# A change to a kernel

A Trainium2 kernel in raw Bass. Each change is traced through the code before it is run; then its result is given, and at the end why.

## The inputs

From the reference program:

~~~python
kernel_name = 'mk_recurrent_d1_jaxref_r4_4041e5'
~~~

The reference program's inputs, by name, type and shape:

~~~text
L0_attn_x: float32 [8, 512, 256]
L0_attn_Wq: float32 [256, 1024]
L0_attn_Wk: float32 [256, 1024]
L0_attn_Wv: float32 [256, 1024]
L0_attn_Wg: float32 [256, 1024]
L0_attn_Wo: float32 [1024, 256]
L0_attn_bw: float32 [256, 16]
L0_attn_bb: float32 [16]
L0_attn_gkw: float32 [256, 16]
L0_attn_gkb: float32 [16]
L0_attn_qcw: float32 [1024, 1, 4]
L0_attn_qcb: float32 [1024]
L0_attn_kcw: float32 [1024, 1, 4]
L0_attn_kcb: float32 [1024]
L0_attn_vcw: float32 [1024, 1, 4]
L0_attn_vcb: float32 [1024]
L0_attn_A_log: float32 [16]
L0_attn_D_param: float32 [16]
L0_attn_dt_bias: float32 [16]
L0_attn_onorm_w: float32 [64]
L0_ffn_wqkv: float32 [2, 256, 1536]
L0_ffn_q_scale: float32 [2, 64]
L0_ffn_k_scale: float32 [2, 64]
L0_ffn_wo: float32 [2, 512, 256]
L0_ffn_ln_g: float32 [2, 256]
L0_ffn_ln_b: float32 [2, 256]
L0_ffn_w1: float32 [2, 256, 1364]
L0_ffn_b1: float32 [2, 1364]
L0_ffn_w2: float32 [2, 682, 256]
L0_ffn_b2: float32 [2, 256]
~~~

## The kernel

This version passes the check below. Parts that the changes do not touch are left out, as marked.

~~~python
import numpy as np
import concourse.bass as bass
from concourse import mybir
from contextlib import ExitStack
F32 = mybir.dt.float32
ALU = mybir.AluOpType
ACT = mybir.ActivationFunctionType
AX = mybir.AxisListType
B, T, D = 8, 512, 256
P = 128
NT = T // P
KC = D // P
LAYERS, FH, DH = 2, 8, 64
# ... lines 14 to 24 left out
def ffn_phase(nc, ctx, io, scratch):
# ... lines 26 to 77 left out
    ps = ctx.enter_context(nc.psum_tensor("f_ps", [P, 8, 512], F32))
# ... lines 79 to 139 left out
    def flat(t):
        return t[(slice(None),) * len(t.shape)]
    @block.sync
    def _(sp):
# ... lines 144 to 146 left out
        for dst, src in loads[::-1]:
            sp.dma_start(flat(dst), src).then_inc(loaded, 16)
# ... lines 149 to 205 left out
    def _(act):
# ... lines 207 to 223 left out
        with act.Fori(0, B) as b:
            for l in range(LAYERS):
# ... lines 226 to 240 left out
                for n, (part, w) in enumerate(TURN):
# ... lines 242 to 249 left out
                    dst = (qT, kT)[part]
                    nc.scalar.activation(dst[:, :, w * P:(w + 1) * P],
# ... lines 252 to 291 left out
    def _(dve):
# ... lines 293 to 302 left out
        for rows, ms in ((slice(0, P), slice(0, HM - 1)), (slice(0, HROWS[HM - 1]), slice(HM - 1, HM))):
# ... lines 304 to 324 left out
        with dve.Fori(0, B) as b:
            for l in range(LAYERS):
# ... lines 327 to 444 left out
                dst = xT[:, :, 1:T + 1] if l < LAYERS - 1 else xo
                for c in range(KC):
# ... lines 447 to 449 left out
                    nc.vector.scalar_tensor_tensor(out=dst[:, c, :], in0=ps[:, 4 + c, :],
# ... lines 451 to 454 left out
    def _(pe):
        pe.wait_ge(loaded, 1 + LOADED)
        mm = nc.tensor.matmul
        def shifted(c, t0, t1):
            return xT[:, c, 1 - c + t0:1 - c + t1]
        for l in range(LAYERS):
            for k in range(2):
                for m in range(HM):
                    r, col = HROWS[m], (l * 2 + k) * HM + m
                    for c in range(KC):
                        last = mm(ps[:r, 7, col:col + 1], w1[:, l, c, k * HID + m * P:k * HID + m * P + r],
# ... lines 466 to 474 left out
        with pe.Fori(0, B) as b:
            for l in range(LAYERS):
# ... lines 477 to 480 left out
                def project_v(w):
# ... lines 482 to 485 left out
                    for c in range(KC):
                        last = mm(ps[:, 6 + w % 2, :], shifted(c, w * P, (w + 1) * P),
                                  wqkv[:, l, c, 2 * INNER:3 * INNER], start=c == 0, stop=c == KC - 1)
                    last.then_inc(v_ps, 1)
                for n in range(2 * NT):
# ... lines 491 to 494 left out
                    for c in range(KC):
                        last = mm(ps[:, n % 4, :], shifted(c, w * P, (w + 1) * P),
# ... lines 497 to 513 left out
                def scores(u):
# ... lines 515 to 522 left out
                    for j in range(2):
                        rows = slice(j * DH, (j + 1) * DH)
                        last = mm(ps[:, 2 * (u % 2) + j, k0:2 * P], qT[rows, a, w * P:(w + 1) * P],
# ... lines 526 to 536 left out
                def weigh_v(u):
# ... lines 538 to 544 left out
                    for j in range(2):
                        h = 2 * a + j
                        for k in range(k0, 2):
                            last = mm(ps[:, 6, h * DH:(h + 1) * DH], pT[:, u % 2, 2 * j + k, :],
# ... lines 549 to 562 left out
                for _ in range(WARM):
                    mm(ps[:, 4, :], ident[:, :], wqkv[:, l, 0, 0:512], start=True, stop=True)
# ... lines 565 to 572 left out
                    if u % PAIRS == 0 and u > 0:
                        transpose_o(u // PAIRS - 1)
                transpose_o(NT - 1)
                pe.wait_ge(oT_rdy, 1 + it * NT + NT)
                pe.wait_ge(sm_rdy, 1 + it * NT * FH + NT * FH)
                for c in range(KC):
                    for a in range(PAIRS):
                        last = mm(ps[:, c, :], wo[:, l, a, c * P:(c + 1) * P], oT[:, a, :], start=a == 0, stop=a == PAIRS - 1)
                    last.then_inc(wo_ps, 1)
                for c in range(KC):
                    pe.wait_ge(x1_rdy, 1 + it * KC + c + 1)
                    last = mm(ps[:, 2, :], mean_w[:, :], shifted(c, 0, T), start=c == 0, stop=c == KC - 1)
                last.then_inc(mean_ps, 1)
                def variance():
                    for c in range(KC):
                        pe.wait_ge(xsq_rdy, 1 + it * KC + c + 1)
                        last = mm(ps[:, 3, :], mean_w[:, :], xsq[:, c, :], start=c == 0, stop=c == KC - 1)
                    last.then_inc(var_ps, 1)
                pe.wait_ge(xc_rdy, 1 + it * KC + KC)
                pe.wait_ge(w1_rdy, 1 + 1 + LAYERS * KC)
                for m in range(HM):
                    r = HROWS[m]
                    if m >= 3:
                        pe.wait_ge(am_rdy, 1 + it * HM + m - 2)
                    for part in range(2):
                        for c in range(KC):
                            last = mm(ps[:r, UP_BANK[m % 3] + part, :],
                                      w1[:, l, c, part * HID + m * P:part * HID + m * P + r], xc[:, c, :],
                                      start=c == 0, stop=c == KC - 1)
                    last.then_inc(up_ps, 1)
                    if m == 0:
                        variance()
                if l == LAYERS - 1:
                    pe.wait_ge(std_rdy, 1 + it + 1)
                    transpose_xn(b + 1)
                pe.wait_ge(am_rdy, 1 + it * HM + 4)
                for c in range(KC):
                    for m in range(HM):
                        r = HROWS[m]
                        if c == 0:
                            pe.wait_ge(hh_rdy, 1 + it * HM + m + 1)
                        last = mm(ps[:, 4 + c, :], w2[:r, l, m, c * P:(c + 1) * P], hh[:r, m, :], start=m == 0, stop=m == HM - 1)
                    last.then_inc(dn_ps, 1)
def ffn_constants():
    i = np.arange(0, DH, 2, dtype=np.float32)
    inv = (1.0 / 10000.0 ** (i / DH)).astype(np.float32)
    t = np.arange(T, dtype=np.float32)
    fr = t[:, None] * inv[None, :]
    fr = np.concatenate([fr, fr], -1)
    base = (i + 0.4 * DH) / (1.4 * DH)
    power = (t - T // 2) / 64.0
    s = base[None, :] ** power[:, None]
    s = np.concatenate([s, s], -1)
    sign = np.where(np.arange(DH) < DH // 2, -1.0, 1.0)
    trig = np.stack([np.cos(fr) * s, np.sin(fr) * s * sign, np.cos(fr) / s, np.sin(fr) / s * sign], 1)
    trig = trig.astype(np.float32).reshape(NT, P, 4, DH).transpose(1, 0, 2, 3)
    ii, jj = np.arange(P)[:, None], np.arange(P)[None, :]
    mask = np.concatenate([np.where(jj < ii, NEG, 0.0), np.where(jj > ii, NEG, 0.0)], 1).astype(np.float32)
    return dict(trig=np.ascontiguousarray(trig), mask=mask, ident=np.eye(P, dtype=np.float32),
                mean_w=np.full((P, P), 1.0 / D, np.float32))
def ffn_layout(i):
    c = ffn_constants()
    g = lambda n: np.asarray(i["L0_ffn_" + n])
    chunks = lambda a: np.ascontiguousarray(a.reshape(LAYERS, -1, P, a.shape[-1]).transpose(2, 0, 1, 3))
    w2 = np.zeros((LAYERS, HM * P, D), np.float32)
    w2[:, :HID] = g("w2")
    b1 = np.zeros((LAYERS, 2, HM * P), np.float32)
    b1[:, :, :HID] = g("b1").reshape(LAYERS, 2, HID)
    vec = np.stack([g("ln_g"), g("ln_b"), g("b2")], 1)
    swap = lambda a: np.concatenate([a[:, DH // 2:], a[:, :DH // 2]], 1)
    sc = np.stack([g("q_scale"), swap(g("q_scale")), g("k_scale"), swap(g("k_scale"))], 1)
    c |= dict(x=np.asarray(i["L0_attn_x"]), wqkv=chunks(g("wqkv")), wo=chunks(g("wo")), w1=chunks(g("w1")),
              w2=chunks(w2), b1=np.ascontiguousarray(b1.reshape(LAYERS, 2, HM, P).transpose(3, 0, 1, 2)),
              vecs=np.ascontiguousarray(vec.reshape(LAYERS, 3, KC, P).transpose(3, 0, 1, 2)),
              scales=np.ascontiguousarray(np.broadcast_to(sc[None], (P, LAYERS, 4, DH))))
    return c
H, TAPS = 16, 4
GH = 4
GW = GH * DH
NG = H // GH
# ... lines 653 to 658 stand in the diff
BL = 16
NBL = P // BL
RMS_EPS = 1e-6
LOG_FLOOR = -200.0
def delta_phase(nc, ctx, io, scratch, out):
    def sb(name, shape):
        return ctx.enter_context(nc.sbuf_tensor("d_" + name, shape, F32))
    sems = []
    def sem(name):
        sems.append(ctx.enter_context(nc.semaphore("d_" + name)))
        return sems[-1]
    wqkv = sb("wqkv", [P, 3, KC, H * DH])
    wg = sb("wg", [P, KC, H * DH])
    wo = sb("wo", [P, H * DH // P, D])
    wgate = sb("wgate", [P, KC, 2 * H])
    cw = sb("cw", [P, 3, H * DH // P, TAPS + 1])
    rows = sb("rows", [P, 5, H])
    onw = sb("onw", [P, DH])
    rope = sb("rope", [P, NT, 2, 2, DH // 2])
    tri = sb("tri", [P, 4, P])
    mshift = sb("mshift", [P, P])
    m16 = sb("m16", [P, 2 * BL])
    ident = sb("ident", [P, P])
    INCL, EXCL, AFTER, ALL = range(4)
    xnT = sb("xnT", [P, KC, T])
    zg = sb("zg", [P, NT, 2 * H])
    eb = sb("eb", [P, NT, H])
    ab = sb("ab", [P, NT, H])
    sp1 = sb("sp1", [P, NT, H])
    expA = sb("expA", [P, H])
    la = sb("la", [P, NT, H])
    coef = sb("coef", [P, 6, NT, H])
    BETA, G_INCL, G_EXCL, G_AFTER, G_ALL, B_AFTER = range(6)
    acc = sb("acc", [P, 2, T])
    xc = sb("xc", [P, 3, CT, T])
    gsb = sb("gsb", [P, 2, NT, GW])
    m1 = sb("m1", [P, 2 * GW])
    m2 = sb("m2", [P, 2 * GW])
    qk = sb("qk", [P, 2, 2, GW])
    ss = sb("ss", [P, 2 * GH])
    rn = sb("rn", [P, 2 * GH])
    qkd = sb("qkd", [P, GH])
    sq = m1
    kbg = sb("kbg", [P, 2, GW])
    qg = sb("qg", [P, GW])
    kqT = sb("kqT", [P, GP, 2, P])
    kbT = sb("kbT", [P, GP, P])
    lm = sb("lm", [P, GH, P])
    ex = sb("ex", [P, GH, P])
    em = sb("em", [P, GH, P])
    LT = sb("LT", [P, NT, GH, P])
    AT = sb("AT", [P, 2, NT, GH, P])
    kgT = sb("kgT", [P, 2, NT, GP, P])
    qgT = sb("qgT", [P, 2, NT, GP, P])
    kl = sb("kl", [P, 2, NT, GW])
    v = sb("v", [P, 2, NT, GW])
    dq = sb("dq", [P, 2, NT, GH])
    gt = sb("gt", [P, 2, NT, GP])
    LB = sb("LB", [P, BL, BL])
    TB = sb("TB", [P, BL, BL])
    pb = sb("pb", [P, BL * BL])
    qkp = pb[:, 0:GW]
    T16 = sb("T16", [P, NQ, 2 * BL])
    R16 = sb("R16", [P, NQ, 2 * BL])
    Y16 = sb("Y16", [P, NQ, 2 * BL])
    T32 = kbg[:, :, :].rearrange("p k (q t) -> p (k q) t", t=32)
    R32, Y32 = R16, Y16
    T64 = sb("T64", [P, NQ, 64])
    Y64 = T64
    Rf = sb("Rf", [P, NQ, P])
    St = sb("St", [P, 2, GP, DH])
    Sg = sb("Sg", [P, GP, DH])
    rh = sb("rh", [P, GP, 2, DH])
    us = sb("us", [P, GH, DH])
    vq = sb("vq", [P, GP, 2, DH])
    ms = sb("ms", [P, NQ])
    ro = sb("ro", [P, NQ])
    on = sb("on", [P, NT, GW])
    oT = sb("oT", [P, H * DH // P, T])
    gate = sb("gate", [P, KC, T])
# ... lines 739 to 741 left out
    ps = ctx.enter_context(nc.psum_tensor("d_ps", [P, 8, 512], F32))
# ... lines 743 to 850 left out
    def flat(t):
        return t[(slice(None),) * len(t.shape)]
# ... lines 853 to 861 left out
    def _(sp):
        for x in sems:
            sp.sem_inc(x, 1)
        def inverse_io(i):
# ... lines 866 to 869 left out
            for r in range(4):
                q = slice(32 * r, 32 * r + 32)
# ... lines 872 to 897 left out
        for dst, src in loads[::-1]:
            sp.dma_start(flat(dst), src).then_inc(loaded, 16)
# ... lines 900 to 930 left out
    def _(pool):
# ... lines 932 to 939 left out
        def decay_rhs(i, s, bt, c):
            n = lambda k=1, m=1: i * NT * m + c * m + k
            hs = slice(s * GH, (s + 1) * GH)
# ... lines 943 to 961 left out
        def prepare_q(i, s, bt, c):
            n = lambda k=1, m=1: i * NT * m + c * m + k
            hs = slice(s * GH, (s + 1) * GH)
# ... lines 965 to 967 left out
        def prepare_k(i, s, bt, c):
            par = s % 2
            hs = slice(s * GH, (s + 1) * GH)
            tt(hd(kl[:, par, c, :]), hd(qk[:, c % 2, 1, :]), heads(coef[:, B_AFTER, c, hs]), ALU.mult).then_inc(kl_rdy, 1)
        def recur(i, s, bt, c):
            n = lambda k=1, m=1: i * NT * m + c * m + k
            par = s % 2
            if 0 < c < NT - 1:
                pool.wait_ge(st_rdy, 1 + val(i, NT - 1, c))
                pool.wait_ge(gt_rdy, 1 + 2 * n())
                tt(Sg[:, :, :], St[:, (c - 1) % 2, :, :], heads(gt[:, par, c, :], GP), ALU.mult).then_inc(sg_rdy, 1)
# ... lines 979 to 981 left out
            tt(vq[:, :, :, :].rearrange("p a j d -> p (a j) d"), hd(v[:, par, c, :]), heads(dq[:, par, c, :]), ALU.mult).then_inc(vq_rdy, 1)
# ... lines 983 to 1022 left out
    def _(act):
# ... lines 1024 to 1058 left out
        def intake(i, s, bt, c):
            n = lambda k=1, m=1: i * NT * m + c * m + k
            par = s % 2
            act.wait_ge(vin_ps, 1 + n())
            A(v[:, par, c, :], ps[:, V_BANK[c], 0:GW], ACT.Copy).then_inc(v_rdy, 1)
# ... lines 1064 to 1066 left out
            for j in range(2):
                r = slice(j * DH, (j + 1) * DH)
                A(gt[r, par, c, :], coef[r, G_ALL, c, s * GH:(s + 1) * GH].rearrange("p (a j) -> p a j", j=2)[:, :, j],
# ... lines 1070 to 1080 left out
        def prepare(i, s, bt, c, now):
            n = lambda k=1, m=1: i * NT * m + c * m + k
            par = s % 2
# ... lines 1084 to 1090 left out
            A(kgT[:, par, c, :, :].rearrange("p a t -> p (a t)"), ps[:, 4, GW:2 * GW], ACT.Copy).then_inc(kgT_rdy, 1)
            act.wait_ge(qg_ps, 1 + n())
            A(qgT[:, par, c, :, :].rearrange("p a t -> p (a t)"), ps[:, 5, 0:GW], ACT.Copy).then_inc(qgT_rdy, 1)
        def recur(i, s, bt, c):
# ... lines 1095 to 1097 left out
            A(flat(us).rearrange("p h d -> p (h d)"), ps[:, 2, 0:GW], ACT.Copy).then_inc(us_rdy, 1)
# ... lines 1099 to 1110 left out
        def merge32(i):
            act.wait_ge(y32_ps, 1 + i + 1)
            for r in range(2):
                q = slice(64 * r + 32, 64 * r + 64)
                A(Y32[q, :, :].rearrange("p q t -> p (q t)"), ps[q, 7, :], ACT.Copy).then_inc(y32_rdy, 1)
        def merge32_end(i):
            act.wait_ge(r32_ps, 1 + i + 1)
            for r in range(2):
                q = slice(64 * r, 64 * r + 32)
# ... lines 1120 to 1193 left out
    def _(dve):
        V = nc.vector
        V.memset(one_t[:, :], 1.0).then_inc(init0, 1)
        dve.wait_ge(loaded, 1 + LOADED)
        dve.wait_ge(init0, 1 + 2)
        def gates(nb):
# ... lines 1200 to 1203 left out
            V.tensor_tensor(z3, ps[:, 3, 0:2 * H * NT].rearrange("p (c h) -> p c h", c=NT),
# ... lines 1205 to 1207 left out
            V.tensor_tensor(zg[:, :, H:], zg[:, :, H:], rows[:, 2:3, :].to_broadcast([P, NT, H]), ALU.add).then_inc(zg_rdy, 1)
            dve.wait_ge(zg_rdy, 1 + 2 * nb + 2)
            dve.wait_ge(eb_rdy, 1 + nb + 1)
            V.tensor_scalar(eb[:, :, :], eb[:, :, :], 1.0, None, ALU.add).then_inc(gstep, 1)
            dve.wait_ge(gstep, 1 + nb * 4 + 1)
            V.reciprocal(coef[:, BETA, :, :], eb[:, :, :]).then_inc(gstep, 1)
            dve.wait_ge(sp_rdy, 1 + nb + 1)
            V.scalar_tensor_tensor(out=sp1[:, :, :], in0=zg[:, :, H:], scalar=0.0, in1=sp1[:, :, :],
                                   op0=ALU.max, op1=ALU.add).then_inc(gstep, 1)
            dve.wait_ge(gstep, 1 + nb * 4 + 3)
            V.scalar_tensor_tensor(out=sp1[:, :, :], in0=sp1[:, :, :], scalar=-1.0,
# ... lines 1219 to 1221 left out
            V.tensor_scalar(la[:, :, :], sp1[:, :, :], LOG_FLOOR, None, ALU.max).then_inc(la_rdy, 1)
            dve.wait_ge(sum_rdy, 1 + nb + 1)
            V.tensor_tensor(coef[:, B_AFTER, :, :], coef[:, BETA, :, :], coef[:, G_AFTER, :, :], ALU.mult).then_inc(coef_rdy, 1)
        def conv_items(i, s, ns):
            for n in ns:
# ... lines 1227 to 1229 left out
                for k in range(1, TAPS):
                    if k > 1:
                        dve.wait_ge(cv_mid, 1 + val(i, 12, 2 * n + k - 1))
                    V.scalar_tensor_tensor(out=a[:, k:], in0=ps[:, CV_BANK[n], 0:T - k],
                                           scalar=cw[:, X, s * CT + t, TAPS - 1 - k:TAPS - k], in1=a[:, k:],
                                           op0=ALU.mult, op1=ALU.add).then_inc(cv_mid if k < TAPS - 1 else cv_acc, 1)
        def intake(i, s, bt, c):
# ... lines 1237 to 1240 left out
            for e, m, name in ((0, m1, rot_rdy), (1, m2, rot_rdy)):
                V.tensor_tensor(m[:, :].rearrange("p (h a i) -> p h a i", h=2 * GH, a=2),
                                src[:, :, e:e + 1, :].to_broadcast([P, 2 * GH, 2, DH // 2]),
                                rope[:, c, e:e + 1, :, :].to_broadcast([P, 2 * GH, 2, DH // 2]), ALU.mult).then_inc(name, 1)
        def norms(i, s, bt, c):
# ... lines 1246 to 1248 left out
            V.tensor_reduce(ss[:, :], hd(sq[:, :], 2 * GH), AX.X, ALU.add).then_inc(ss_mid, 1)
            dve.wait_ge(ss_mid, 1 + n())
            V.tensor_scalar(ss[:, :], ss[:, :], RMS_EPS, None, ALU.add).then_inc(ss_rdy, 1)
        def scale_keys(i, s, bt, c):
# ... lines 1253 to 1255 left out
            for k, name in ((0, BETA), (1, G_INCL)):
                V.tensor_tensor(hd(kbg[:, k, :]), hd(qk[:, c % 2, 1, :]), heads(coef[:, name, c, s * GH:(s + 1) * GH]),
                                ALU.mult).then_inc(kbg_rdy, 1)
        def mask_decay(i, s, bt, c):
# ... lines 1260 to 1262 left out
            V.tensor_tensor(em[:, :, 1:], ex[:, :, 0:P - 1], mshift[:, 1:].rearrange("p (o t) -> p o t", o=1).to_broadcast([P, GH, P - 1]),
                            ALU.mult).then_inc(em_rdy, 1)
        def products(i, s, bt, c):
            n = lambda k=1, m=1: i * NT * m + c * m + k
            par = s % 2
            dve.wait_ge(kk_ps, 1 + n())
            dve.wait_ge(em_rdy, 1 + n())
            for j in range(2):
                bank = ps[:, 6 + j, :].rearrange("p (a k t) -> p a k t", a=GP, k=2)
                pick = lambda t: t.rearrange("p (a j) t -> p a j t", j=2)[:, :, j, :]
                V.tensor_tensor(pick(LT[:, c, :, :]), bank[:, :, 0, :], pick(ex[:, :, :]), ALU.mult).then_inc(lt_rdy, 1)
                V.tensor_tensor(pick(AT[:, par, c, :, :]), bank[:, :, 1, :], pick(em[:, :, :]), ALU.mult).then_inc(at_rdy, 1)
        def dot_qk(i, s, bt, c):
            n = lambda k=1, m=1: i * NT * m + c * m + k
            dve.wait_ge(qkn_rdy, 1 + n())
            V.tensor_tensor(qkp, qk[:, c % 2, 0, :], qk[:, c % 2, 1, :], ALU.mult).then_inc(qkd_mid, 1)
            dve.wait_ge(qkd_mid, 1 + 2 * n(0) + 1)
            V.tensor_reduce(qkd[:, :], hd(qkp), AX.X, ALU.add).then_inc(qkd_mid, 1)
            dve.wait_ge(qkd_mid, 1 + 2 * n())
            V.tensor_tensor(dq[:, s % 2, c, :], qkd[:, :], rows[:, 4, s * GH:(s + 1) * GH], ALU.mult).then_inc(dq_rdy, 1)
        def substitute(i):
            dve.wait_ge(lb_rd, 1 + i * 32 + 32)
            dve.wait_ge(tb_wr, 1 + i * 32)
            for t in range(1, BL):
                k = val(i, 2 * (BL - 1), 2 * t - 1)
                pv = pb[:, 0:t * t].rearrange("p (c j) -> p c j", c=t)
                V.tensor_tensor(pv, LB[:, 0:t, t:t + 1].rearrange("p j o -> p o j").to_broadcast([P, t, t]),
                                TB[:, 0:t, 0:t].rearrange("p j c -> p c j"), ALU.mult).then_inc(tbs, 1)
                dve.wait_ge(tbs, 1 + k)
                last = V.tensor_reduce(TB[:, t, 0:t], pv, AX.X, ALU.add, negate=True).then_inc(tbs, 1)
                dve.wait_ge(tbs, 1 + k + 1)
            V.memset(pb[:, 0:1], 0.0).then_inc(tb_step, 1)
        def merge16(i):
            dve.wait_ge(t16_rd, 1 + i * 64 + 64)
            V.transpose(flat(R16).rearrange("p q t -> p (q t)"), flat(T16).rearrange("p q t -> p (q t)")).then_inc(b16_rdy, 1)
            dve.wait_ge(b16_ps, 1 + 2 * i + 1)
            dve.wait_ge(r32_ps, 1 + i)
            dve.wait_ge(t32_ps, 1 + i)
            V.tensor_tensor(flat(Y16), ps[:, 4, :].rearrange("p (q t) -> p q t", q=NQ),
                            m16[:, :].rearrange("p (o t) -> p o t", o=1).to_broadcast([P, NQ, 32]), ALU.mult).then_inc(b16_rdy, 1)
        def merge16_end(i):
            dve.wait_ge(b16_ps, 1 + 2 * i + 2)
            V.tensor_tensor(flat(kbg).rearrange("p k n -> p (k n)"), flat(T16).rearrange("p q t -> p (q t)"), ps[:, 6, :],
                            ALU.subtract).then_inc(b32_rdy, 1)
            dve.wait_ge(b32_rdy, 1 + 2 * i + 1)
            V.transpose(flat(R32).rearrange("p q t -> p (q t)"), flat(kbg).rearrange("p k n -> p (k n)")).then_inc(b32_rdy, 1)
        def merge32(i):
            dve.wait_ge(b32_rdy, 1 + 2 * i + 2)
            dve.wait_ge(u_ps, 1 + i * NT)
            for r in range(4):
                q = slice(32 * r, 32 * r + 32)
                V.tensor_copy(Rf[q, :, q], R32[q, :, :]).then_inc(rf_a, 1)
            dve.wait_ge(y64_ps, 1 + i)
            for r in range(2):
                q = slice(32 * r, 32 * r + 32)
                V.tensor_copy(T64[q, :, q], T32[q, :, :]).then_inc(t64_rdy, 1)
        def merge32_end(i):
            dve.wait_ge(t32_ps, 1 + i + 1)
            V.tensor_scalar(T64[32:64, :, 0:32], ps[32:64, 0, :].rearrange("p (q t) -> p q t", q=NQ), -1.0, None,
                            ALU.mult).then_inc(t64_rdy, 1)
        def solve_rhs(i, s, bt, c):
            n = lambda k=1, m=1: i * NT * m + c * m + k
            par = s % 2
            if c > 0:
                dve.wait_ge(x_ps, 1 + val(i, NT - 1, c))
                dve.wait_ge(u_ps, 1 + n(0))
                dve.wait_ge(v_rdy, 1 + n())
                for j in range(2):
                    V.tensor_tensor(rh[:, :, j, :], v[:, par, c, :].rearrange("p (a j d) -> p a j d", a=GP, j=2)[:, :, j, :],
                                    ps[:, j, 0:GP * DH].rearrange("p (a d) -> p a d", a=GP), ALU.subtract).then_inc(rh_rdy, 1)
        def state(i, s, bt, c):
            if c < NT - 1:
                dve.wait_ge(s_ps, 1 + val(i, NT - 1, c + 1))
                dst = St[:, c % 2, :, :].rearrange("p a d -> p (a d)")
                src = ps[:, 2, GW:GW + GP * DH]
                if c == 0:
                    V.tensor_copy(dst, src).then_inc(st_rdy, 1)
                else:
                    dve.wait_ge(sg_rdy, 1 + val(i, NT - 2, c))
                    V.tensor_tensor(dst, flat(Sg).rearrange("p a d -> p (a d)"), src, ALU.add).then_inc(st_rdy, 1)
        def outputs(i, s, bt, c):
            n = lambda k=1, m=1: i * NT * m + c * m + k
            dve.wait_ge(o_ps, 1 + n())
            dve.wait_ge(vq_rdy, 1 + n())
            if c == 0:
                dve.wait_ge(oT_ps, 1 + 2 * i)
# ... lines 1349 to 1355 stand in the diff
            dve.wait_ge(ro_rdy, 1 + i)
            V.tensor_reduce(ms[:, :], hd(osq(s), NQ), AX.X, ALU.add).then_inc(ms_mid, 1)
            dve.wait_ge(ms_mid, 1 + i + 1)
            V.tensor_scalar(ms[:, :], ms[:, :], 1.0 / DH, RMS_EPS, ALU.mult, ALU.add).then_inc(ms_rdy, 1)
        def output(b):
            for m in range(KC):
                dve.wait_ge(wo_ps, 1 + b * KC + m + 1)
                if m == 0:
                    dve.wait_ge(gate_in, 1 + b * 16 + 16)
                    dve.wait_ge(zT_ps, 1 + b * 2)
                V.tensor_tensor(z[:, m, :], ps[:, m, :], gate[:, m, :], ALU.mult).then_inc(z_rdy, 1)
            dve.wait_ge(x_in, 1 + b * 16 + 16)
            for k in range(2):
                dve.wait_ge(zT_ps, 1 + b * 2 + k + 1)
                xv = xio[:, 2 * k:2 * k + 2, :].rearrange("p w n -> p (w n)")
                V.tensor_tensor(xv, xv, ps[:, 2 + k, :], ALU.add).then_inc(xo_rdy, 1)
        gates(0)
        conv_items(0, 0, range(6))
        def tiles(i, s, bt, now=None):
            for c in range(NT):
                if now and c > 0:
                    solve_rhs(*now, c - 1)
                scale_keys(i, s, bt, c)
                mask_decay(i, s, bt, c)
                if c + 1 < NT:
                    norms(i, s, bt, c + 1)
                dot_qk(i, s, bt, c)
                if now and c > 0:
                    state(*now, c - 1)
                    outputs(*now, c - 1)
                if c + 2 < NT:
                    intake(i, s, bt, c + 2)
                if now and c == 0:
                    dve.wait_ge(y64_ps, 1 + now[0] + 1)
                products(i, s, bt, c)
        intake(0, 0, 0, 0)
        norms(0, 0, 0, 0)
        intake(0, 0, 0, 1)
        tiles(0, 0, 0)
        conv_items(1, 1, range(0, 2))
        substitute(0)
        conv_items(1, 1, range(2, 4))
        dve.wait_ge(init1, 1 + 5)
        merge16(0)
        intake(1, 1, 0, 0)
        conv_items(1, 1, range(4, 6))
        merge16_end(0)
        merge32(0)
        norms(1, 1, 0, 0)
        merge32_end(0)
        intake(1, 1, 0, 1)
        with dve.Fori(0, B) as b:
            for s in range(NG):
                i = b * NG + s
                tiles(i + 1, (s + 1) % NG, b + (s + 1) // NG, (i, s, b))
                solve_rhs(i, s, b, NT - 1)
                conv_items(i + 2, (s + 2) % NG, range(0, 1))
                outputs(i, s, b, NT - 1)
                substitute(i + 1)
                mean_squares(i, s)
                if s == 2:
                    gates(b + 1)
                conv_items(i + 2, (s + 2) % NG, range(1, 2))
                conv_items(i + 2, (s + 2) % NG, range(2, 4))
                merge16(i + 1)
                intake(i + 2, (s + 2) % NG, b + (s + 2) // NG, 0)
                conv_items(i + 2, (s + 2) % NG, range(4, 6))
                merge16_end(i + 1)
                merge32(i + 1)
                norms(i + 2, (s + 2) % NG, b + (s + 2) // NG, 0)
                intake(i + 2, (s + 2) % NG, b + (s + 2) // NG, 1)
                merge32_end(i + 1)
                if s == NG - 1:
                    output(b)
    @block.tensor
    def _(pe):
        mm, tr = nc.tensor.matmul, nc.tensor.transpose
        def gates(nb):
            pe.wait_ge(xn_in, 1 + nb * 16 + 16)
            if not isinstance(nb, int):
# ... lines 1436 to 1438 left out
            for c in range(NT):
                for k in range(KC):
                    last = mm(ps[:, 3, c * 2 * H:(c + 1) * 2 * H], xnT[:, k, c * P:(c + 1) * P], wgate[:, k, :],
                              start=k == 0, stop=k == KC - 1)
            last.then_inc(zg_ps, 1)
        def gate_sums(nb):
            pe.wait_ge(la_rdy, 1 + nb + 1)
            for k in range(4):
                last = mm(ps[:, 2, k * NT * H:(k + 1) * NT * H], tri[:, k, :], la[:, :, :].rearrange("p c h -> p (c h)"),
                          start=True, stop=True)
            last.then_inc(sum_ps, 1)
        def g_proj(i, s, bt, cs):
            for c in cs:
# ... lines 1452 to 1461 left out
                for k in range(KC):
                    last = mm(ps[:, 2 + c % 2, 0:GW], xnT[:, k, c * P:(c + 1) * P], wg[:, k, s * GW:(s + 1) * GW],
                              start=k == 0, stop=k == KC - 1)
                last.then_inc(g_ps, 1)
        def conv(i, s, bt, ns):
            for n in ns:
# ... lines 1468 to 1478 left out
                for k in range(KC):
                    last = mm(ps[:, CV_BANK[n], :], wqkv[:, X, k, s * GW + t * P:s * GW + (t + 1) * P], xnT[:, k, :],
# ... lines 1481 to 1509 left out
        def decay_sums(i, s, bt, c):
# ... lines 1511 to 1517 left out
            mm(ps[:, 6, :], tri[:, AFTER, :], lm[:, :, :].rearrange("p h t -> p (h t)"), start=True, stop=True).then_inc(e_ps, 1)
        def keys_T(i, s, bt, c):
# ... lines 1520 to 1523 left out
            for t in range(GP):
# ... lines 1525 to 1529 left out
            for k in range(2):
                for t in range(GP):
                    last = tr(ps[:, 4, k * GW + t * P:k * GW + (t + 1) * P], kbg[:, k, t * P:(t + 1) * P], ident[:, :])
            last.then_inc(kb_ps, 1)
        def queries_T(i, s, bt, c):
# ... lines 1535 to 1537 left out
            for t in range(GP):
                last = tr(ps[:, 5, t * P:(t + 1) * P], qg[:, t * P:(t + 1) * P], ident[:, :])
            last.then_inc(qg_ps, 1)
        def products(i, s, bt, c):
            n = lambda k=1, m=1: i * NT * m + c * m + k
            pe.wait_ge(kqT_rdy, 1 + n())
            pe.wait_ge(kbT_rdy, 1 + n())
            pe.wait_ge(ex_rdy, 1 + n())
            for j in range(2):
                r = slice(j * DH, (j + 1) * DH)
                for a in range(GP):
                    last = mm(ps[:, 6 + j, a * 2 * P:(a + 1) * 2 * P], kbT[r, a, :],
                              kqT[r, a, :, :].rearrange("p k t -> p (k t)"), start=True, stop=True)
            last.then_inc(kk_ps, 1)
        LTq = LT[:, :, :, :].rearrange("p c h t -> p (c h) t")
        def merge16(i, s, bt):
            pe.wait_ge(t16_rd, 1 + i * 64 + 64)
            pe.wait_ge(cv_acc, 1 + val(i + 1, 6, 4))
            pe.sem_inc(passed, 1)
            for r in range(4):
                q = slice(32 * r, 32 * r + 32)
                for m in range(NQ):
                    last = mm(ps[q, 4, 32 * m:32 * m + 32], LTq[q, m, q], T16[q, m, :], start=True, stop=True)
            last.then_inc(b16_ps, 1)
            intake(i + 1, s, bt, 0)
            g_proj(i + 1, s, bt, range(2))
            pe.wait_ge(b16_rdy, 1 + 2 * i + 2)
            pe.sem_inc(passed, 1)
            for r in range(4):
                q = slice(32 * r, 32 * r + 32)
                for m in range(NQ):
                    last = mm(ps[q, 6, 32 * m:32 * m + 32], R16[q, m, :], Y16[q, m, :], start=True, stop=True)
            last.then_inc(b16_ps, 1)
            g_proj(i + 1, s, bt, range(2, NT))
        def merge32(i):
            pe.wait_ge(b32_rdy, 1 + 2 * i + 1)
            pe.sem_inc(passed, 1)
            for r in range(2):
                q1, q2 = slice(64 * r, 64 * r + 32), slice(64 * r + 32, 64 * r + 64)
                for m in range(NQ):
                    last = mm(ps[q2, 7, 32 * m:32 * m + 32], LTq[q1, m, q2], T32[q1, m, :], start=True, stop=True)
            last.then_inc(y32_ps, 1)
        def merge32_end(i):
            pe.wait_ge(y32_rdy, 1 + 2 * i + 2)
            pe.wait_ge(b32_rdy, 1 + 2 * i + 2)
            pe.sem_inc(passed, 1)
            for r in range(2):
                q1, q2 = slice(64 * r, 64 * r + 32), slice(64 * r + 32, 64 * r + 64)
                for m in range(NQ):
                    last = mm(ps[q1, 1, 32 * m:32 * m + 32], Y32[q2, m, :], R32[q2, m, :], start=True, stop=True)
            last.then_inc(r32_ps, 1)
            q2 = slice(32, 64)
            pe.wait_ge(v_rdy, 1 + val(i + 1, NT, 1))
            pe.sem_inc(passed, 1)
            for m in range(NQ):
                last = mm(ps[q2, 0, 32 * m:32 * m + 32], R32[q2, m, :], Y32[q2, m, :], start=True, stop=True)
            last.then_inc(t32_ps, 1)
        def merge64(i, s, bt):
            if s == 0:
                pe.wait_ge(z_rdy, 1 + KC * bt)
            pe.wait_ge(t64_rdy, 1 + 3 * i + 3)
            pe.wait_ge(rf_b, 1 + 2 * i + 2)
            pe.sem_inc(passed, 1)
            for m in range(NQ):
                last = mm(ps[64:, m // 8, 64 * (m % 8):64 * (m % 8) + 64], LTq[0:64, m, 64:], T64[0:64, m, :], start=True, stop=True)
            last.then_inc(y64_ps, 1)
        def merge64_end(i):
            pe.wait_ge(y64_rdy, 1 + 2 * i + 2)
            pe.wait_ge(rf_a, 1 + 4 * i + 4)
            pe.sem_inc(passed, 1)
            for m in range(NQ):
                last = mm(ps[0:64, m // 8, 64 * (m % 8):64 * (m % 8) + 64], Y64[64:, m, :], Rf[64:, m, 64:], start=True, stop=True)
            last.then_inc(r64_ps, 1)
        def carried(i, s, bt, c):
            n = lambda k=1, m=1: i * NT * m + c * m + k
            par = s % 2
            if c == 0:
                pe.wait_ge(rf_a, 1 + 4 * i + 4)
                pe.wait_ge(rf_b, 1 + 2 * i + 2)
                pe.wait_ge(rf_c, 1 + 2 * i + 2)
                pe.wait_ge(oT_rdy, 1 + CT * i)
                pe.wait_ge(kl_rdy, 1 + val(i, NT, NT))
                pe.wait_ge(v_rdy, 1 + val(i, NT, NT))
                pe.wait_ge(at_rdy, 1 + val(i, 2 * NT, 2 * NT))
                pe.wait_ge(xo_rdy, 1 + 2 * bt)
                pe.wait_ge(cv_acc, 1 + val(i + 1, 6, 6))
            pe.wait_ge(os_rdy, 1 + 2 * n(0))
            if c > 0:
                pe.wait_ge(st_rdy, 1 + val(i, NT - 1, c))
                for j in range(2):
                    r = slice(j * DH, (j + 1) * DH)
# ... lines 1629 to 1634 stand in the diff
                pe.wait_ge(rh_rdy, 1 + val(i, 2 * (NT - 1), 2 * c))
            for h in range(GH):
                rhs = rh[:, h // 2, h % 2, :] if c > 0 else v[:, par, c, h * DH:(h + 1) * DH]
                last = mm(ps[:, 2, h * DH:(h + 1) * DH], Rf[:, c * GH + h, :], rhs, start=True, stop=True)
            last.then_inc(u_ps, 1)
        def recur(i, s, bt, c):
            n = lambda k=1, m=1: i * NT * m + c * m + k
            par = s % 2
            pe.wait_ge(us_rdy, 1 + n())
            if c < NT - 1:
                for h in range(GH):
                    a, j = h // 2, h % 2
                    last = mm(ps[j * DH:(j + 1) * DH, 2, GW + a * DH:GW + (a + 1) * DH], kl[:, par, c, h * DH:(h + 1) * DH],
                              us[:, h, :], start=True, stop=True)
                last.then_inc(s_ps, 1)
# ... lines 1650 to 1660 stand in the diff
            pe.wait_ge(g_rdy, 1 + val(i + 2, NT, NT))
            for k in range(CT):
                for c in range(NT):
                    last = tr(ps[:, 2 + k, c * P:(c + 1) * P], on[:, c, k * P:(k + 1) * P], ident[:, :])
                last.then_inc(oT_ps, 1)
        def output(b, i):
            pe.wait_ge(rf_b, 1 + 2 * (i + 1) + 2)
            pe.wait_ge(t64_rdy, 1 + 3 * (i + 1) + 3)
            pe.wait_ge(oT_rdy, 1 + b * NG * CT + NG * CT)
            for m in range(KC):
                for k in range(H * DH // P):
                    last = mm(ps[:, m, :], wo[:, k, m * P:(m + 1) * P], oT[:, k, :], start=k == 0, stop=k == H * DH // P - 1)
                last.then_inc(wo_ps, 1)
            pe.wait_ge(z_rdy, 1 + b * KC + KC)
            for k in range(2):
                for w in range(2):
                    for m in range(KC):
                        last = tr(ps[:, 2 + k, w * D + m * P:w * D + (m + 1) * P], z[:, m, (2 * k + w) * P:(2 * k + w + 1) * P], ident[:, :])
                last.then_inc(zT_ps, 1)
        pe.wait_ge(loaded, 1 + LOADED)
        gates(0)
        gate_sums(0)
        conv(0, 0, 0, range(6))
        g_proj(0, 0, 0, range(NT))
        def tiles(i, s, bt, now=None):
            for c in range(NT):
                if now and c > 1:
                    carried(*now, c - 1)
                if c > 0:
                    decay_sums(i, s, bt, c)
                if now and c == 0:
                    merge64(*now)
                if now and c == 1:
                    carried(*now, 0)
                if now and c > 0:
                    solve(*now, c - 1)
                keys_T(i, s, bt, c)
                queries_T(i, s, bt, c)
                if c + 2 < NT:
                    intake(i, s, bt, c + 2)
                if now and c > 0:
                    recur(*now, c - 1)
                products(i, s, bt, c)
                if c + 1 < NT:
                    intake_v(i, s, bt, c + 1)
                if now and c == 0:
                    merge64_end(now[0])
        intake(0, 0, 0, 0)
        intake_v(0, 0, 0, 0)
        intake(0, 0, 0, 1)
        decay_sums(0, 0, 0, 0)
        tiles(0, 0, 0)
        conv(1, 1, 0, range(6))
        pe.wait_ge(init1, 1 + 5)
        merge16(0, 1, 0)
        merge32(0)
        intake_v(1, 1, 0, 0)
        intake(1, 1, 0, 1)
        decay_sums(1, 1, 0, 0)
        merge32_end(0)
        with pe.Fori(0, B) as b:
            for s in range(NG):
                i = b * NG + s
                tiles(i + 1, (s + 1) % NG, b + (s + 1) // NG, (i, s, b))
                carried(i, s, b, NT - 1)
                conv(i + 2, (s + 2) % NG, b + (s + 2) // NG, range(0, 1))
                solve(i, s, b, NT - 1)
                conv(i + 2, (s + 2) % NG, b + (s + 2) // NG, range(1, 2))
                recur(i, s, b, NT - 1)
                conv(i + 2, (s + 2) % NG, b + (s + 2) // NG, range(2, 6))
                if s == 2:
                    gates(b + 1)
                    gate_sums(b + 1)
                merge16(i + 1, (s + 2) % NG, b + (s + 2) // NG)
                merge32(i + 1)
                intake_v(i + 2, (s + 2) % NG, b + (s + 2) // NG, 0)
                intake(i + 2, (s + 2) % NG, b + (s + 2) // NG, 1)
                decay_sums(i + 2, (s + 2) % NG, b + (s + 2) // NG, 0)
                merge32_end(i + 1)
                out_heads(i, s)
# ... lines 1741 to 1786 left out
~~~

## The check

Each version is built for the chip and then run in the instruction-level simulator with its race detector on. The run must end, and the outputs must be finite and agree with the reference within bounds. A version can fail by a data race, a semaphore race, a deadlock, NaN or inf, wrong values, a read of memory that it has not written, or a refusal by the build. The simulator fills memory that was never written with NaN and refuses most reads of bytes that still belong to an earlier tile.

## Change 1, to the kernel above

~~~diff
--- before.py
+++ after.py
@@ -653,6 +653,7 @@
 GP = GH // 2
 CT = GW // P
 NQ = NT * GH
+O_COL = GP * DH
 CV_BANK = (4, 5, 6, 7, 0, 1)
 V_BANK = (0, 5, 5, 5)
 IN_BANK = (5, 4, 3, 3)
@@ -1349,7 +1350,7 @@
                 dve.wait_ge(zT_ps, 1 + 2 * bt)
             o4 = on[:, c, :].rearrange("p (a j d) -> p a j d", a=GP, j=2)
             for j in range(2):
-                V.tensor_tensor(o4[:, :, j, :], ps[:, j, 0:GP * DH].rearrange("p (a d) -> p a d", a=GP), vq[:, :, j, :],
+                V.tensor_tensor(o4[:, :, j, :], ps[:, j, O_COL:O_COL + GP * DH].rearrange("p (a d) -> p a d", a=GP), vq[:, :, j, :],
                                 ALU.add).then_inc(os_rdy, 1)
         def mean_squares(i, s):
             dve.wait_ge(osq_rdy, 1 + i + 1)
@@ -1629,6 +1630,11 @@
                     for a in range(GP):
                         last = mm(ps[:, j, a * DH:(a + 1) * DH], kgT[r, par, c, a, :], St[r, (c - 1) % 2, a, :], start=True, stop=True)
                 last.then_inc(x_ps, 1)
+                for a in range(GP):
+                    for j in range(2):
+                        r = slice(j * DH, (j + 1) * DH)
+                        mm(ps[:, j, O_COL + a * DH:O_COL + (a + 1) * DH], qgT[r, par, c, a, :], St[r, (c - 1) % 2, a, :],
+                           start=a == 0, stop=False, skip_group_check=True)
         def solve(i, s, bt, c):
             par = s % 2
             if c > 0:
@@ -1650,11 +1656,8 @@
             pe.wait_ge(v_rdy, 1 + val(i + 1, NT, 1))
             for h in range(GH):
                 a, j = h // 2, h % 2
-                r = slice(j * DH, (j + 1) * DH)
-                dst = ps[:, j, a * DH:(a + 1) * DH]
-                if c > 0:
-                    mm(dst, qgT[r, par, c, a, :], St[r, (c - 1) % 2, a, :], start=True, stop=False)
-                last = mm(dst, AT[:, par, c, h, :], us[:, h, :], start=c == 0, stop=True)
+                last = mm(ps[:, j, O_COL + a * DH:O_COL + (a + 1) * DH], AT[:, par, c, h, :], us[:, h, :], start=c == 0,
+                          stop=True, skip_group_check=True)
             last.then_inc(o_ps, 1)
         def out_heads(i, s):
             pe.wait_ge(og_rdy, 1 + i + 1)
~~~

### Trace

1. The hunks, in order.
- Hunk 1 adds `O_COL = GP * DH`. With `GH = 4`, `GP = 2` and `DH = 64`, it is 128.
- Hunk 2, VectorE `outputs`: the PSUM read moves from `ps[:, j, 0:128]` to `ps[:, j, 128:256]`, banks 0 and 1. `os_rdy` is unchanged.
- Hunk 3, TensorE `carried`, under `c > 0`: four new matmuls of `qgT` against `St` into `ps[:, j, O_COL + a*DH : ...]`, with `start=a == 0` and `stop=False`, placed after `last.then_inc(x_ps, 1)`. They increment no semaphore.
- Hunk 4, TensorE `recur`: the `qgT` matmul is removed, and the `AT` matmul moves to columns 128..255 with `start=c == 0`. `o_ps` is unchanged.

2. Shapes and operands. `qgT[r, par, c, a, :]` is [64, 128] and `St[r, (c - 1) % 2, a, :]` is [64, 64], both starting at partition `j * 64`. The output is [128, 64] fp32 and ends at column 256 of 512, inside one bank. The row half `j` also picks the bank, so the two row tiles never share a bank. No SBUF or PSUM space is added. The removed block held two local names and one matmul; no wait goes with it.

3. Is `St` ready at the new place? The printed `pe.wait_ge(st_rdy, 1 + val(i, NT - 1, c))` stands in `carried` ahead of the `kgT` matmuls, which read the same `St[r, (c - 1) % 2, a, :]`. That wait covers the new reads. The next overwrite of that slot is `state(c + 1)`, behind `s_ps` from a later matmul. The Trainium skill, page "TensorE: Matmul & The Clock Gate", states that matmuls start and end in program order, so the `s_ps` increment follows the new reads.

4. Is `qgT` ready? ScalarE writes `qgT[:, par, c]` in `prepare` and increments `qgT_rdy`; that belongs to the `tiles` pass of group i, one group before its use. No `qgT_rdy` wait is printed in `carried` or in `recur`. The lines that wait on it are left out, so this point is not decided here.

5. Written-bits, `c > 0`. The Trainium skill, page "PSUM — Partial Sum Buffer", states that a starting matmul clears the bits of the whole bank on the quadrants it writes and keeps the data. Bank j in order:
- `kgT` a=0, start: clears, writes 0..63.
- `kgT` a=1, start: clears, writes 64..127. The data in 0..63 stays.
- `qgT` a=0, start: clears the bits, writes 128..191, sets their bits. Columns 0..127 keep their data for `solve_rhs`.
- `qgT` a=1, no start: bits of 192..255 are clear, so it overwrites and sets them.
- `recur`, `AT` with `start=False`: h=0..3 accumulate onto 128..191 and 192..255 of banks 0 and 1, provided no start touched those banks in between.

6. What runs between `carried(c)` and `recur(c)` on TensorE? In `tiles`: `decay_sums` writes bank 6, `solve` bank 2, `keys_T` bank 4 in its printed lines, `queries_T` bank 5, and `intake` at c+2 uses `IN_BANK[2] = IN_BANK[3] = 3`. For the last chunk: `conv` items 0 and 1 use `CV_BANK` 4 and 5, and items 4 and 5 (banks 0, 1) come after `recur`. The first destination in `keys_T` is left out. On the printed lines the sums hold. For c = 0 all four `AT` matmuls start and each writes its own 64 columns, so `outputs` reads columns written in the same pass.

7. Reuse of columns 128..255 against the previous `outputs` read. `pe.wait_ge(os_rdy, 1 + 2 * n(0))` in `carried` asks, for i=0, c=1, for 1 + 2·1 = 3: the initial 1 plus the two adds of `outputs(0)`. For c=3 it asks for 7, after `outputs(2)`. The new writes come behind that wait, and the previous read is finished.

8. Neighbours of the new matmuls against VectorE. Before the change `x_ps` was incremented by the last matmul of `carried`, and TensorE touched banks 0 and 1 again only in `recur`, behind `solve`, whose `pe.wait_ge(rh_rdy, ...)` follows both reads of `solve_rhs`. Now the TensorE stream for c=1, i=0 is: four `kgT` matmuls, the last with `then_inc(x_ps, 1)`; four `qgT` matmuls into banks 0, 1, 0, 1; then `decay_sums` and `solve` with its `rh_rdy` wait. Does anything keep the `qgT` writes apart from the reads in `solve_rhs`?

9. The waits of `solve_rhs(c=1)`, one by one.
- `dve.wait_ge(x_ps, ...)` is met when the last `kgT` matmul completes, which is before the four new matmuls complete.
- `dve.wait_ge(u_ps, 1 + n(0))` asks for 2, given by `solve(0)`, which precedes `carried(1)` in the TensorE stream.
- `dve.wait_ge(v_rdy, 1 + n())` is an increment of ScalarE from the `intake` of that group.
None of these comes from the new matmuls or from a later TensorE instruction. Earlier VectorE waits do not help either: the instruction before is `products(c_tile=1)` behind `kk_ps`, from the TensorE `products` of the previous tile step, again ahead of `carried(1)`. In the other direction, TensorE has no wait between `then_inc(x_ps, 1)` and the new matmuls, so they are not held until `rh_rdy`.

10. What the unordered pair touches. VectorE reads `ps[:, j, 0:128]` on all 128 partitions; TensorE writes `ps[:, j, 128:256]` on all 128 partitions. The bytes are disjoint, but bank and quadrants are the same. The Trainium skill, page "PSUM — Partial Sum Buffer", states that a TensorE write and a VectorE read on one bank and quadrant collide even at disjoint columns, and that guarding must be by bank, not by address. The `x_ps` increment releases the read of bank 0 exactly as the new writes into banks 0 and 1 run. The same pattern repeats for c=2 and for c=3, where `carried(i, s, b, NT - 1)` pairs with `solve_rhs(i, s, b, NT - 1)`, in every group.

11. Semaphore counts. No increment or wait is added or removed, so `x_ps`, `o_ps` and `os_rdy` reach the same values in the same program order, and no new cycle of waits can form. The keyword `skip_group_check` is new; the Trainium skill does not say how the build treats it, and the finding does not rest on it.

12. Weighing. The values come out right by the bit trace of steps 5 and 6, and the counts are unchanged. The missing order of steps 8 to 10 is in the printed lines and holds on every schedule: the `qgT` writes into banks 0 and 1 and the `solve_rhs` reads of those banks have no semaphore between them. It is first met in group 0 at c=1. The open `qgT_rdy` question of step 4 is only possible, and would be a race as well. The forecast is a PSUM bank conflict reported as a data race.

Verdict before the run: it fails with a data race (chance of passing: 7 in 100).

### Result

The version failed with a data race.

~~~text
PsumBankConflict: PSUM bank conflict (core 0): DVE READ(d_ps) and the earlier PE WRITE(d_ps) both use PSUM bank 0, partitions 0-31, and nothing orders them: the earlier instruction is PE instruction #4823 and engine DVE is only synchronized with PE instructions through #4820.
Prior Instruction I-8097 :  PE Matmult out=[dt.float32@d_ps_set+192:[[4096, 128], [1, 64]]] in=[dt.float32@d_St_set+64:[[256, 64], [1, 64]], dt.float32@d_qgT_set+384:[[2048, 64], [1, 128]]] start_tensor_calc=False stop_tensor_calc=False tile_size=(64, 128) tile_position=(0, 0) 
Current Instruction I-5653 : DVE TensorTensor wait:S[d_v_rdy]>=R[DVE_tmp_5650] out=[dt.float32@d_rh_set:[[256, 128], [128, 2], [1, 64]]] in=[dt.float32@d_v_set+256:[[2048, 128], [128, 2], [1, 64]], dt.float32@d_ps_set:[[4096, 128], [1, 128]]] op=AluOpType.subtract  update:S[d_rh_rdy]++1
~~~

## Trying a fix

Step 9 found this: I-8097, the Matmult PE #4823 writing column 192 of `ps` bank 0, follows #4820, the last PE instruction known to DVE's `solve_rhs` read I-5653. The `x_ps` increment must sit on the last `qgT` matmul, covering both banks and every c > 0.

~~~diff
--- before.py
+++ after.py
@@ -1630,10 +1630,10 @@
                     for a in range(GP):
                         last = mm(ps[:, j, a * DH:(a + 1) * DH], kgT[r, par, c, a, :], St[r, (c - 1) % 2, a, :], start=True, stop=True)
-                last.then_inc(x_ps, 1)
                 for a in range(GP):
                     for j in range(2):
                         r = slice(j * DH, (j + 1) * DH)
-                        mm(ps[:, j, O_COL + a * DH:O_COL + (a + 1) * DH], qgT[r, par, c, a, :], St[r, (c - 1) % 2, a, :],
-                           start=a == 0, stop=False, skip_group_check=True)
+                        last = mm(ps[:, j, O_COL + a * DH:O_COL + (a + 1) * DH], qgT[r, par, c, a, :], St[r, (c - 1) % 2, a, :],
+                                  start=a == 0, stop=False, skip_group_check=True)
+                last.then_inc(x_ps, 1)
         def solve(i, s, bt, c):
             par = s % 2
~~~

`solve_rhs` now starts after all eight matmuls, and TensorE returns to banks 0 and 1 in `recur`, behind the `rh_rdy` wait of `solve`. The count of `x_ps` is unchanged, and no wait lies between its old and its new place, so no deadlock arises. The written-bits keep their order. Left are the unprinted `qgT_rdy` wait, the unprinted first bank of `keys_T`, and a read beside an open accumulation; all three look unlikely to fail. Chance of passing: 88 in 100.

The patched version passed the check.

The run confirms that the missing order is closed and that no second fault lay behind it in the simulator; the patched version was not run on a chip. The patch cures the fault and keeps both aims of the change, the separate columns and the early `qgT` matmuls. It gives up the overlap of those four matmuls with the reads in `solve_rhs`, which the bank rule forbids. The forecast's three doubts raised no failure. The count is safe because the patch puts no wait between the old and the new place of the increment; the `os_rdy` and `st_rdy` waits of `carried` stand before both places.

## Why change 1 failed

Before the change, the `rh_rdy` wait in `solve` kept the next TensorE writes to banks 0 and 1 behind the reads in `solve_rhs`. The deciding rule is in the message and in the Trainium skill, page "PSUM — Partial Sum Buffer": two engines on one bank and quadrant must be ordered, even at disjoint columns.

A chip could be harmed too, where the two accesses overlap in time: that page reports status 1004 and mostly wrong data for colliding reads.

The trace in hindsight. Steps 8 to 10 decided it, and they hold. Step 3 is false in one detail: `state(c + 1)` is the next overwrite of the slot only for c=1, since `state` writes nothing at c = NT - 1; for c=2 and c=3 the next overwrite is `state(1)` and `state(0)` of the next group, also behind an `s_ps` from a later matmul, so its conclusion stands. The result settles the doubt of step 11: the build accepts `skip_group_check`. The patched version reads `qgT` in `carried` with no added wait, so the doubt of step 4 raised no race in the simulator. Steps 4 and 6 rested on left-out lines (the `qgT_rdy` wait, the first destination in `keys_T`, the destination in `intake`, the unprinted part of `decay_sums`), and the `x_ps`, `st_rdy` and `rh_rdy` counts go through `val`, whose definition is not printed.

To carry over. When matmuls are added after the one that carries a `then_inc`, check which PSUM banks they write and whether the reader released by that semaphore reads the same bank and quadrant. Disjoint columns do not separate them. Where it does, either the increment that releases the read sits on the last of these matmuls, on a later one or on a drain after them, or the added matmuls wait until the read has finished.
